# A change to a kernel

A Trainium2 kernel in raw Bass. Each change is traced through the code before it is run; then its result is given, and at the end why.

## The inputs

From the reference program:

~~~python
kernel_name = 'mk_cond_resid_d4_seqx_r2_3679d4'
~~~

The reference program's inputs, by name, type and shape:

~~~text
x: float32 [2, 2048, 512]
condB_zX: float32 [2]
condB_zY: float32 [2]
condB_zR: float32 [2]
itok_B_0_3: int32 [2]
itok_B_0_30: int32 [2]
itok_B_0_2: int32 [2]
L1_cond_lora_A: float32 [4, 16, 512]
L1_cond_lora_B: float32 [4, 512, 16]
L1_cond_lang_embed: float32 [4, 512]
L2_cond_W: float32 [32, 512, 512]
L2_cond_b: float32 [32, 512]
L3_cond_W1: float32 [512, 128]
L3_cond_b1: float32 [128]
L3_cond_v: float32 [128]
~~~

## The kernel

This version passes the check below. Parts that the changes do not touch are left out, as marked.

~~~python
from contextlib import ExitStack
import numpy as np
import concourse.bass as bass
from concourse import mybir
F32 = mybir.dt.float32
F32R = mybir.dt.float32r
I32 = mybir.dt.int32
ALU = mybir.AluOpType
ACT = mybir.ActivationFunctionType
AX_X = mybir.AxisListType.X
P = 128
NEG = -1.0e30
def fused_layers(nc, x, z_x, z_y, z_r, lang_ids, cat_ids, prompt_ids, lora_a, lora_b, lang_embed,
                 cat_w, cat_b, w1, b1, v, out):
    BATCH, S, D = x.shape
    RANK = lora_a.shape[1]
    ATT = w1.shape[1]
    KC = D // P
    T = 4
    ROWS = P * T
    GROUPS = S // ROWS
    NG = BATCH * GROUPS
    NBLK = S // P
    NHALF = T // 2
    assert (KC, NBLK, RANK, ATT) == (4, 16, 16, P) and T == KC
    with ExitStack() as ctx:
        def sb(name, shape, dt=F32):
            return ctx.enter_context(nc.sbuf_tensor(name, shape, dt))
        def sem(name):
# ... lines 30 to 36 stand in the diff
        row_no = sb("row_no", [P, NBLK], I32)
        row_nof = sb("row_nof", [P, NBLK])
        zs = sb("zs", [P, 3, BATCH])
        coef = sb("coef", [P, 2, BATCH])
        pid_i = sb("pid_i", [P, BATCH], I32)
# ... lines 42 to 46 left out
        count = sb("count", [P, BATCH, NBLK])
# ... lines 48 to 53 left out
        diagb = sb("diagb", [NBLK, NBLK])
# ... lines 55 to 61 stand in the diff
        e_lo = sb("e_lo", [P, NBLK], F32R)
        bmb = sb("bmb", [P, NBLK])
        zc = sb("zc", [P, NBLK])
        rz = sb("rz", [P, BATCH, NBLK])
# ... lines 66 to 68 left out
        at = [(nc.sbuf_base + 63) // 64 * 64]
# ... lines 70 to 74 left out
        def over(name, shape, dt, where, end):
            assert where + int(np.prod(shape[1:])) * 4 <= end
            return nc.alloc_sbuf_tensor_at(name, shape, dt, offset=where)
        (y0, y_at), (y1, _) = [sb_at(f"y{i}", [P, T + 2, D + 2]) for i in range(2)]
        y = [y0, y1]
        quad = [sb_at(f"quad{i}", [P, NHALF, D])[0] for i in range(2)]
        lap, _ = sb_at("lap", [P, NHALF, D])
        (x1a, x1_at), (x1b, _) = [sb_at(f"x1_{i}", [P, NHALF, D]) for i in range(2)]
        x1 = [x1a, x1b]
        (xh0, xt0_at), (xl0, _) = sb_at("xt_hi0", [P, KC, ROWS], F32R), sb_at("xt_lo0", [P, KC, ROWS], F32R)
        (xh1, xt1_at), (xl1, _) = sb_at("xt_hi1", [P, KC, ROWS], F32R), sb_at("xt_lo1", [P, KC, ROWS], F32R)
        xt_hi, xt_lo = [xh0, xh1], [xl0, xl1]
        xt_end = at[0]
        g_hi, g_lo, gw_hi, gw_lo, g_at = [], [], [], [], []
# ... lines 89 to 94 left out
        a_st, _ = sb_at("a_st", [P, D], F32R)
        b_st, _ = sb_at("b_st", [P, D], F32R)
        g_end = at[0]
        w1_sb, _ = sb_at("w1_sb", [P, KC, ATT])
        c_st = [sb_at(f"c_st{b}", [64, D], F32R)[0] for b in range(BATCH)]
# ... lines 100 to 106 stand in the diff
        a_raw = [x3[:, 20 + b, :] for b in range(BATCH)]
# ... lines 108 to 110 left out
        vec_rows = x3[0:BATCH * KC + 2, 17, 128:256]
        pool_tmp = x3[:, 17, 256:384]
        below, above = x3[:, 16, 0:P], x3[:, 16, P:2 * P]
        sel_f = x3[:, 16, 2 * P:4 * P].rearrange("p (i m) -> p i m", i=2)
        cbias = [x3[:, 14 + b, :] for b in range(BATCH)]
# ... lines 116 to 123 left out
        ot = [ot_all[:, i, :] for i in range(4)]
# ... lines 125 to 134 stand in the diff
        ph1 = over("ph1", [P, NBLK, P], F32R, g_at[1], g_end)
        pl1 = over("pl1", [P, NBLK, P], F32R, g_at[1] + 4 * row, g_end)
        us1 = over("us1", [P, NBLK, P], F32R, g_at[1] + 8 * row, g_end)
        ph, pl, us = [ph0, ph1], [pl0, pl1], [us0, us1]
        banks = [ctx.enter_context(nc.psum_tensor(f"bank{i}", [P, 512], F32)) for i in range(8)]
        main_ps, pre_ps, tr_ps, sc_ps, misc = banks[0:3], banks[3], banks[4:6], banks[6], banks[7]
        nm_ps = [misc, tr_ps[1]]
        z_ps = tr_ps[0]
        sum_ps = pre_ps
# ... lines 144 to 151 stand in the diff
        out_stored = [sem(f"out_stored{i}") for i in range(4)]
        pool_step = sem("pool_step")
        zeroed = sem("zeroed")
        consts_made = sem("consts_made")
        masks_made = sem("masks_made")
        pads_made = sem("pads_made")
        dve_step = sem("dve_step")
# ... lines 159 to 175 left out
        piece_hi = sem("piece_hi")
        piece_dve = sem("piece_dve")
        piece_act = sem("piece_act")
        g_split = sem("g_split")
        soft_pe = sem("soft_pe")
        soft_dve = sem("soft_dve")
        e_made = sem("e_made")
        e_split = sem("e_split")
        ew_made = sem("ew_made")
# ... lines 185 to 192 stand in the diff
        xl_dve = sem("xl_dve")
        xl_pool = sem("xl_pool")
        sums_made = sem("sums_made")
        cs_hi = sem("cs_hi")
        cs_made = sem("cs_made")
# ... lines 198 to 204 stand in the diff
        def count_of(mine, upto):
            return sum(1 for m in range(upto + 1) if mine(m))
# ... lines 207 to 215 left out
        def low_by_pool(blk):
            return blk in POOL_LOWS
        def wait_low(eng, blk):
            if low_by_pool(blk):
# ... lines 220 to 232 stand in the diff
        def y_count(n):
            return 16 * sum(y_loads(m) for m in range(n % 2, n + 1, 2))
        def wait_low_buffer(eng, blk):
# ... lines 236 to 242 left out
            else:
                eng.wait_ge(main_made, T * NG)
        def low_part(eng, blk):
            q = blk % NBLK
# ... lines 247 to 252 stand in the diff
            def load_group(n):
# ... lines 254 to 284 left out
            def load_weights(b):
                cat = sp.value_load(idx[0:1, b:b + 1], min_val=0, max_val=cat_w.shape[0] - 1)
                lang = sp.value_load(idx[0:1, BATCH + b:BATCH + b + 1], min_val=0, max_val=lora_a.shape[0] - 1)
                if b:
                    wait_piece_read(sp, PIECES * (b - 1) + 9)
                    sp.wait_ge(g_split, (KC + 1) * b)
                sp.dma_start(wg, cat_w[bass.ds(cat, 1)].rearrange("a (c p) o -> p (a c) o", p=P)
                             ).then_inc(w_loaded[b], 16)
                sp.dma_start(b_raw[b], lora_b[bass.ds(lang, 1)].rearrange("a (c p) r -> p (a c) r", p=P)
                             ).then_inc(w_loaded[b], 16)
                if b == 0:
                    sp.wait_ge(zeroed, 1)
                for i in range(4):
                    sp.dma_start(a_raw[b][32 * i:32 * i + RANK, :],
                                 lora_a[bass.ds(lang, 1)].rearrange("a r d -> (a r) d")
                                 ).then_inc(w_loaded[b], 16)
                sp.dma_start(b_bc[b], cat_b[bass.ds(cat, 1)].to_broadcast([P, D])).then_inc(w_loaded[b], 16)
            def load_embed(b):
# ... lines 303 to 316 stand in the diff
            for n in range(4, NG):
                load_group(n)
        @block.gpsimd
        def _(pool):
            steps = [0]
            def step(ins):
                steps[0] += 1
                ins.then_inc(pool_step, 1)
            def link(ins):
                step(ins)
                pool.wait_ge(pool_step, steps[0])
# ... lines 328 to 335 left out
                                    base=0, pattern=[[-1, P]], channel_multiplier=1))
# ... lines 337 to 343 stand in the diff
                                 y[n % 2][:, 1:T + 1, 2:D:D - 3]).then_inc(pads_made, 1)
            pads(0)
            step(pool.memset(below, 0.0))
# ... lines 347 to 352 stand in the diff
            step(pool.affine_select(out=above, in_=above, compare_op=ALU.is_ge, fill=1.0,
                                    base=0, pattern=[[1, P]], channel_multiplier=-1))
            pads(1)
            step(pool.affine_select(out=rep[:].rearrange("q (a m) -> q a m", m=NBLK),
                                    in_=rep[:].rearrange("q (a m) -> q a m", m=NBLK),
                                    compare_op=ALU.not_equal, fill=1.0,
# ... lines 359 to 365 stand in the diff
            link(pool.tensor_tensor(kind[:, 2, :], kind[:, 0, :], kind[:, 1, :], ALU.add))
# ... lines 367 to 375 left out
            for b in range(BATCH):
                link(pool.tensor_scalar(count[:, b, :], row_nof[:], count_ab[:, 0, b:b + 1], count_ab[:, 1, b:b + 1],
                                        ALU.mult, ALU.add))
                for m, parts, w in ((mask[:, b, :], ((below, 0), (ident, 1), (above, 2)), P),
                                    (bm[:, b, :], ((below, 0), (ident, NEG), (above, 2)), n),
                                    (bmt[:, b, :], ((below, 2), (ident, NEG), (above, 0)), n)):
                    for i, (c, by) in enumerate(parts):
# ... lines 383 to 385 left out
                        if i:
# ... lines 387 to 416 stand in the diff
                    act.wait_ge(coef_made, 1)
                act.wait_ge(pads_made, n + 1)
                if n:
                    act.wait_ge(l0_step, 10 * (n - 1) + 5 * (h + 1))
                act.activation(quad[h][:], y[n % 2][:, 1 + NHALF * h:1 + NHALF * (h + 1), 1:D + 1],
                               ACT.Identity, bias=coef[:, 1, b:b + 1], scale=coef[:, 0, b:b + 1]
                               ).then_inc(quad_made, 1)
            def split_hi(n, c):
                act.wait_ge(transposed, KC * n + c + 1)
                if n >= 2:
                    act.wait_ge(main_made, T * (n - 1))
                act.activation(xt_hi[n % 2][:, c, :], tr_ps[c % 2][:], ACT.Copy).then_inc(hi_made, 1)
# ... lines 429 to 485 left out
            def high_part(blk):
# ... lines 487 to 489 left out
                if blk >= NBLK:
                    act.wait_ge(pooled, blk - NBLK + 1)
                wait_x3(act, blk)
                act.activation(xh[:, q, :], x3[:, blk, :], ACT.Copy).then_inc(xh_made, 1)
# ... lines 494 to 511 stand in the diff
                if b:
# ... lines 513 to 522 stand in the diff
                               ).then_inc(out_act, 1)
# ... lines 524 to 553 stand in the diff
                        for q in range(4 * k, 4 * k + 4):
# ... lines 555 to 578 stand in the diff
                end_block(q)
        @block.tensor
        def _(pe):
            def piece(b, i):
# ... lines 583 to 620 left out
            def turn_chunk(n, c):
                if c == 0:
                    pe.wait_ge(l0_step, 10 * (n + 1))
                k = KC * n + c
                if k >= 2:
                    pe.wait_ge(lo_made, k - 1)
                rows = tr_ps[c % 2][:].rearrange("d (p t) -> d t p", t=T)
                for t in range(T):
                    m = pe.transpose(rows[:, t, :], x1[t // NHALF][:, t % NHALF, c * P:(c + 1) * P], ident[:])
                m.then_inc(transposed, 1)
# ... lines 631 to 646 left out
            def main_block(n, k):
                b, i, blk = n // GROUPS, n % 2, T * n + k
# ... lines 649 to 660 stand in the diff
            def score_group(n):
                pe.wait_ge(tanh_made, n + 1)
                if n == GROUPS:
                    pe.wait_ge(soft_dve, 1)
# ... lines 665 to 668 left out
            def soft_turn(b):
# ... lines 670 to 672 left out
                pe.transpose(misc[0:NBLK, 0:P], sc[:, b, :], ident[:]).then_inc(soft_pe, 1)
            def soft_spread(b):
                pe.wait_ge(soft_dve, 3 * b + 2)
# ... lines 676 to 707 stand in the diff
                    pe.wait_ge(ew_made, 8 * (b + 1))
                    if b == 0:
                        pe.wait_ge(tanh_made, NG)
# ... lines 711 to 715 left out
# ... lines 716 to 738 stand in the diff
            piece(0, 0)
            for c in range(KC):
# ... lines 741 to 758 stand in the diff
# ... lines 759 to 761 left out
                    if n == NG - 2:
# ... lines 763 to 766 left out
                        elif k == 3:
# ... lines 768 to 796 stand in the diff
            def link(ins):
                chain[0] += 1
                ins.then_inc(dve_step, 1)
                dve.wait_ge(dve_step, chain[0])
# ... lines 801 to 809 left out
            def piece(b, i):
# ... lines 811 to 824 left out
                elif i == 11:
                    dve.wait_ge(piece_hi, 7 * b + 7)
# ... lines 827 to 839 stand in the diff
# ... lines 840 to 860 left out
            def split_lo(n, c):
                dve.wait_ge(hi_made, KC * n + c + 1)
                if n >= 2:
                    dve.wait_ge(main_made, T * (n - 1))
                dve.tensor_tensor(xt_lo[n % 2][:, c, :], tr_ps[c % 2][:], xt_hi[n % 2][:, c, :].bitcast(F32),
                                  ALU.subtract).then_inc(lo_made, 1)
            def soft_take(b):
                dve.wait_ge(score_made, GROUPS * (b + 1))
                dve.tensor_copy(sc[:, b, :], sc_ps[:, b * NBLK:(b + 1) * NBLK]).then_inc(soft_dve, 1)
            def soft_scan(b):
                dve.wait_ge(soft_pe, 3 * b + 1)
                if b == 0:
# ... lines 873 to 878 stand in the diff
                chain[0] += 1
                link(dve.tensor_tensor_scan(pmx[:, 1:P + 1], s16[:], s16[:], NEG, ALU.max, ALU.max))
                dve.tensor_scalar(diagb[:], ident[0:NBLK, 0:NBLK], pmx[:, P:P + 1], None, ALU.mult
                                  ).then_inc(dve_step, 1)
# ... lines 883 to 885 left out
            def soft_max(b):
# ... lines 887 to 892 left out
                link(dve.scalar_tensor_tensor(mrow[:], sfx[:, 1:P + 1], pen[0:NBLK, 2, b:b + 1], mrow[:],
                                              ALU.add, ALU.max))
# ... lines 895 to 910 stand in the diff
                if k >= 2:
                    dve.wait_ge(wt_lo, 2 * (k - 1))
                p = pu[:, j % 2, 0, :, :]
                for i in range(4):
                    dve.scalar_tensor_tensor(p[:, i, :], nm_ps[j % 2][:, i * P:(i + 1) * P],
                                             sc[:, b, 4 * j + i:4 * j + i + 1], mask[:, b, :], ALU.add, ALU.add)
# ... lines 917 to 933 stand in the diff
                dve.tensor_tensor(us[b][64:P, c, :], pu[64:P, j % 2, 1, :, :], us[b][64:P, c, :].bitcast(F32),
                                  ALU.subtract).then_inc(wt_lo, 1)
                dve.tensor_tensor(pl[b][:, c, :], pu[:, j % 2, 0, :, :], ph[b][:, c, :].bitcast(F32), ALU.subtract
                                  ).then_inc(wt_lo, 1)
            def sums_lo(b):
                dve.wait_ge(cs_hi, b + 1)
                for s in (32, 96):
                    m = dve.tensor_tensor(cs[s:s + 32, :], sum_ps[s:s + 32, :], cs[s:s + 32, :].bitcast(F32),
# ... lines 942 to 1001 stand in the diff
                        if k == 0:
                            soft_scan(0)
                        elif k == 1:
# ... lines 1005 to 1042 stand in the diff
                end_block(q)
        @block.sync
        def _(sp):
            for blk in range(BATCH * NBLK):
                b, q = divmod(blk, NBLK)
                wait_out(sp, blk)
                sp.dma_start(out[b, q * P:(q + 1) * P, :], ot[blk % 4]).then_inc(out_stored[blk % 4], 16)
# ... lines 1050 to 1055 stand in the diff
        "L1_cond_lora_B", "L1_cond_lang_embed", "L2_cond_W", "L2_cond_b", "L3_cond_W1", "L3_cond_b1", "L3_cond_v"]
def kernel(**inputs):
# ... lines 1058 to 1061 left out
    for name in _INS:
        a = np.ascontiguousarray(inputs[name])
        arrays[f"in_{name}"] = a
        args.append(nc.dram_tensor(f"in_{name}", a.shape, mybir.dt.from_np(a.dtype), kind="ExternalInput").ap())
    shape = tuple(inputs["x"].shape)
    args.append(nc.dram_tensor("out", shape, F32, kind="ExternalOutput").ap())
# ... lines 1068 to 1070 left out
~~~

## The check

Each version is built for the chip and then run in the instruction-level simulator with its race detector on. The run must end, and the outputs must be finite and agree with the reference within bounds. A version can fail by a data race, a semaphore race, a deadlock, NaN or inf, wrong values, a read of memory that it has not written, or a refusal by the build. The simulator fills memory that was never written with NaN and refuses most reads of bytes that still belong to an earlier tile.

## Change 1, to the kernel above

~~~diff
--- before.py
+++ after.py
@@ -30,7 +30,7 @@
             return ctx.enter_context(nc.semaphore(name))
         x3 = sb("x3", [P, BATCH * NBLK, D])
         ident = sb("ident", [P, P])
-        ident_r = sb("ident_r", [NBLK, NBLK], F32R)
+        pick = sb("pick", [32 + NBLK, NBLK], F32R)
         ones = sb("ones", [P, P])
         rep = sb("rep", [NBLK, P])
         sel = sb("sel", [P, 2, P], F32R)
@@ -55,7 +55,9 @@
         xb16 = sb("xb16", [NBLK, NBLK])
         tmp16 = sb("tmp16", [NBLK, NBLK])
         be = sb("be", [NBLK, 1])
-        zb = sb("zb", [NBLK, 1])
+        e_quad = sb("e_quad", [P, P])
+        zb = sb("zb", [P, BATCH, 2], F32R)
+        ones_r = sb("ones_r", [P, 2], F32R)
         esub = sb("esub", [P, NBLK])
         e_f = sb("e_f", [P, NBLK])
         e_hi = sb("e_hi", [P, NBLK], F32R)
@@ -100,7 +102,7 @@
         ct, _ = sb_at("ct", [P, KC])
         pbias, _ = sb_at("pbias", [P, BATCH])
         h_t, _ = sb_at("h_t", [P, ROWS])
-        assert at[0] <= nc.sbuf_usable_end, at[0]
+        assert at[0] <= nc.sbuf_usable_end, at[0] - nc.sbuf_usable_end
         wg = x3[:, 24:24 + KC, :]
         gt = x3[:, 28:28 + KC, :]
         l1w = [x3[:, 22 + b, :].rearrange("p (c m) -> p c m", c=KC) for b in range(BATCH)]
@@ -125,10 +127,10 @@
         spare = y_at + NBLK * row
         small = []
         for name, w, dt in (("s16", P, F32), ("pmx", P + 1, F32), ("sfx", P + 1, F32), ("mrow", P, F32),
-                            ("nmh", P, F32R), ("nml", P, F32R)):
-            small.append(over(name, [NBLK, w], dt, spare, x1_at))
+                            ("nm_st", P, F32R)):
+            small.append(over(name, [32 + NBLK if name == "nm_st" else NBLK, w], dt, spare, x1_at))
             spare += (w * 4 + 31) // 32 * 32
-        s16, pmx, sfx, mrow, nmh, nml = small
+        s16, pmx, sfx, mrow, nm_st = small
         cs = over("cs", [P, D], F32R, g_at[0] + 8 * row, g_at[1])
         us0 = over("us0", [P, NBLK, P], F32R, g_at[0], g_at[1])
         pu = over("pu", [P, 2, 2, 4, P], F32, g_at[0] + 4 * row, g_at[0] + 8 * row)
@@ -144,8 +146,10 @@
         def piece_bank(b, i):
             if b:
                 return misc
-            return [misc, main_ps[0], main_ps[1], main_ps[2]][i % 4] if i < 6 else [misc, sc_ps][i % 2]
+            return [misc, main_ps[1], main_ps[2], sc_ps][i % 4] if i < 6 else [misc, sc_ps][i % 2]
         idx_loaded = sem("idx_loaded")
+        zs_loaded = sem("zs_loaded")
+        vec_loaded = sem("vec_loaded")
         small_loaded = sem("small_loaded")
         w_loaded = [sem(f"w_loaded{b}") for b in range(BATCH)]
         y_loaded = [sem(f"y_loaded{i}") for i in range(2)]
@@ -185,8 +189,11 @@
         nm_made = sem("nm_made")
         arg_made = sem("arg_made")
         exp_made = sem("exp_made")
+        e_spread = sem("e_spread")
+        zb_hi = sem("zb_hi")
+        zb_made = sem("zb_made")
         z_made = sem("z_made")
-        diag_made = sem("diag_made")
+        rz_made = sem("rz_made")
         wt_hi = sem("wt_hi")
         wt_lo = sem("wt_lo")
         xh_made = sem("xh_made")
@@ -198,7 +205,8 @@
         pooled = sem("pooled")
         out_act = sem("out_act")
         out_dve = sem("out_dve")
-        N_SMALL = 7 + BATCH
+        out_pool = sem("out_pool")
+        N_VEC = BATCH + 2
         N_WLOAD = 7
         PIECES = 13
         BY_ACT = (6, 7, 8, 9, 10, 12)
@@ -220,13 +228,18 @@
                 eng.wait_ge(xl_pool, count_of(low_by_pool, blk))
             else:
                 eng.wait_ge(xl_dve, count_of(lambda m: not low_by_pool(m), blk))
-        def ends_on_dve(blk):
-            return blk % 2 == 1
+        def shared_end(blk):
+            return blk in SHARED_ENDS
+        def wait_bank_taken(eng, blk):
+            if shared_end(blk):
+                eng.wait_ge(out_act, count_of(shared_end, blk))
+            else:
+                eng.wait_ge(out_dve, count_of(lambda m: not shared_end(m), blk))
         def wait_out(eng, blk):
-            if ends_on_dve(blk):
-                eng.wait_ge(out_dve, count_of(ends_on_dve, blk))
+            if shared_end(blk):
+                eng.wait_ge(out_pool, count_of(shared_end, blk))
             else:
-                eng.wait_ge(out_act, count_of(lambda m: not ends_on_dve(m), blk))
+                eng.wait_ge(out_dve, count_of(lambda m: not shared_end(m), blk))
         def y_loads(n):
             g = n % GROUPS
             return (3 if g == 0 else 1) + (3 if g == GROUPS - 1 else 1) + 1
@@ -247,6 +260,8 @@
             wait_low_buffer(eng, blk)
             eng.wait_ge(xh_made, blk + 1)
             return eng.tensor_tensor(xl[q], x3[:, blk, :], xh[:, q, :].bitcast(F32), ALU.subtract)
+        def turn_at(n):
+            return {2: (0, 1), 3: (2, 3)} if n == 0 else {0: (0, 1), 1: (2, 3)}
         block = ctx.enter_context(nc.Block())
         @block.sync
         def _(sp):
@@ -303,14 +318,17 @@
                 lang = sp.value_load(idx[0:1, BATCH + b:BATCH + b + 1], min_val=0, max_val=lora_a.shape[0] - 1)
                 sp.dma_start(vec_rows[b * KC:(b + 1) * KC, :],
                              lang_embed[bass.ds(lang, 1)].rearrange("a (c p) -> (a c) p", p=P)
-                             ).then_inc(small_loaded, 16)
+                             ).then_inc(vec_loaded, 16)
             sp.dma_start(idx[0:1, 0:BATCH], cat_ids.rearrange("(a n) -> a n", a=1)).then_inc(idx_loaded, 16)
             sp.dma_start(idx[0:1, BATCH:2 * BATCH], lang_ids.rearrange("(a n) -> a n", a=1)).then_inc(idx_loaded, 16)
             load_group(0)
             sp.wait_ge(idx_loaded, 32)
-            load_weights(0)
             for b in range(BATCH):
                 load_embed(b)
+            load_weights(0)
+            sp.dma_start(pid_i[:], prompt_ids.rearrange("(a n) -> a n", a=1).to_broadcast([P, BATCH])
+                         ).then_inc(small_loaded, 16)
+            sp.dma_start(w1_sb[:], w1.rearrange("(c p) a -> p c a", p=P)).then_inc(small_loaded, 16)
             for n in range(1, 4):
                 load_group(n)
             load_weights(1)
@@ -337,7 +355,9 @@
             for i, at_row in ((0, RANK), (0, 32 + RANK), (1, 0), (1, 32)):
                 link(pool.affine_select(out=sel_f[:, i, :], in_=sel_f[:, i, :], compare_op=ALU.not_equal, fill=1.0,
                                         base=-at_row, pattern=[[0, P]], channel_multiplier=1))
-            pool.memset(ones[:], 1.0).then_inc(consts_made, 1)
+            step(pool.memset(ones_r[:].bitcast(F32), 1.0))
+            link(pool.memset(ones[:], 1.0))
+            pool.engine_nop().then_inc(consts_made, 1)
             def pads(n):
                 pool.wait_ge(y_loaded[n % 2], y_count(n))
                 pool.tensor_copy(y[n % 2][:, 1:T + 1, 0:D + 2:D + 1],
@@ -347,6 +367,7 @@
             step(pool.memset(above, 0.0))
             step(pool.memset(rep[:], 0.0))
             step(pool.memset(ew[:].bitcast(F32), 0.0))
+            step(pool.memset(e_quad[:], 0.0))
             pool.wait_ge(pool_step, steps[0])
             step(pool.affine_select(out=below, in_=below, compare_op=ALU.is_ge, fill=1.0,
                                     base=0, pattern=[[-1, P]], channel_multiplier=1))
@@ -359,7 +380,7 @@
                                     base=0, pattern=[[0, P // NBLK], [-1, NBLK]], channel_multiplier=1))
             link(pool.iota(row_no[:], [[P, NBLK]], base=1, channel_multiplier=1))
             link(pool.tensor_copy(row_nof[:], row_no[:]))
-            pool.wait_ge(small_loaded, 16 * N_SMALL)
+            pool.wait_ge(small_loaded, 32)
             link(pool.tensor_copy(pidf[:], pid_i[:]))
             link(pool.tensor_scalar(kind[:, 0, :], pidf[:], 0.0, None, ALU.is_equal))
             link(pool.tensor_scalar(kind[:, 1, :], pidf[:], 1.0, None, ALU.is_equal))
@@ -387,30 +408,51 @@
                             link(pool.tensor_tensor(m, m, d, ALU.add))
                 pads(2 + b)
             pool.engine_nop().then_inc(masks_made, 1)
-            for n in range(2 + BATCH, NG):
+            def piece_low(b, i):
+                pool.wait_ge(piece_hi, 7 * b + i + 1)
+                if i == 1:
+                    pool.tensor_tensor(c_st[b][32:64, :], cbias[b][32:64, :], c_st[b][32:64, :].bitcast(F32),
+                                       ALU.subtract).then_inc(g_split, 1)
+                    pool.wait_ge(g_split, (KC + 1) * b + 1)
+                else:
+                    pool.tensor_tensor(g_lo[b][:, i - 2, :], wg[:, i - 2, :], g_hi[b][:, i - 2, :].bitcast(F32),
+                                       ALU.subtract).then_inc(g_split, 1)
+            for i in range(1, 6):
+                piece_low(1, i)
+                if i == 3:
+                    pads(2 + BATCH)
+            for n in range(3 + BATCH, NG):
                 pads(n)
             def weights_of_sums(b):
-                pool.wait_ge(e_split, 2 * (b + 1))
+                pool.wait_ge(e_split, b + 1)
                 if b:
                     pool.wait_ge(sums_made, b)
                 for i in range(4):
                     pool.tensor_copy(ew[:, 32 * i::P + 1], e_hi[:].bitcast(F32)).then_inc(ew_made, 1)
                     pool.tensor_copy(ew[:, 32 * i + NBLK::P + 1], e_lo[:].bitcast(F32)).then_inc(ew_made, 1)
-            for b in range(BATCH):
-                weights_of_sums(b)
-                for q in range(NBLK):
-                    if low_by_pool(b * NBLK + q):
-                        low_part(pool, b * NBLK + q).then_inc(xl_pool, 1)
+            def end_block(blk):
+                if shared_end(blk):
+                    pool.wait_ge(out_act, count_of(shared_end, blk))
+                    pool.tensor_tensor(ot[blk % 4], ot[blk % 4], x3[:, blk, :], ALU.add).then_inc(out_pool, 1)
+            weights_of_sums(0)
+            for q in range(NBLK):
+                end_block(q)
+                if q and low_by_pool(NBLK + q - 1):
+                    low_part(pool, NBLK + q - 1).then_inc(xl_pool, 1)
+                if q == 8:
+                    weights_of_sums(1)
+            if low_by_pool(2 * NBLK - 1):
+                low_part(pool, 2 * NBLK - 1).then_inc(xl_pool, 1)
+            for q in range(NBLK, 2 * NBLK):
+                end_block(q)
         @block.scalar
         def _(act):
-            for dst, src in ((zs[:, 0, :], z_x.rearrange("(a n) -> a n", a=1).to_broadcast([P, BATCH])),
-                             (zs[:, 1, :], z_y.rearrange("(a n) -> a n", a=1).to_broadcast([P, BATCH])),
-                             (zs[:, 2, :], z_r.rearrange("(a n) -> a n", a=1).to_broadcast([P, BATCH])),
-                             (vec_rows[BATCH * KC:BATCH * KC + 1, :], b1.rearrange("(a n) -> a n", a=1)),
-                             (vec_rows[BATCH * KC + 1:BATCH * KC + 2, :], v.rearrange("(a n) -> a n", a=1)),
-                             (pid_i[:], prompt_ids.rearrange("(a n) -> a n", a=1).to_broadcast([P, BATCH])),
-                             (w1_sb[:], w1.rearrange("(c p) a -> p c a", p=P))):
-                act.dma_start(dst, src).then_inc(small_loaded, 16)
+            for i, src in enumerate((z_x, z_y, z_r)):
+                act.dma_start(zs[:, i, :], src.rearrange("(a n) -> a n", a=1).to_broadcast([P, BATCH])
+                              ).then_inc(zs_loaded, 16)
+            for i, src in enumerate((b1, v)):
+                act.dma_start(vec_rows[BATCH * KC + i:BATCH * KC + i + 1, :], src.rearrange("(a n) -> a n", a=1)
+                              ).then_inc(vec_loaded, 16)
             def make_quad(n, h):
                 b = n // GROUPS
                 if n == 0 and h == 0:
@@ -494,18 +536,20 @@
             def soft_exp(b):
                 act.wait_ge(soft_dve, 3 * b + 3)
                 act.activation(e_f[:], esub[:], ACT.Exp).then_inc(e_made, 1)
+            def zb_parts(b):
+                act.wait_ge(soft_pe, 3 * b + 3)
+                act.activation(zb[:, b, :], misc[:, 0:2], ACT.Copy).then_inc(zb_hi, 1)
             def chunk_exp(b, j):
                 act.wait_ge(arg_made, 4 * b + j + 1)
-                for i in range(2):
+                for i in (1, 0):
                     t = pu[:, j % 2, i, :, :]
                     act.activation(t, t, ACT.Exp).then_inc(exp_made, 1)
-            def chunk_hi(b, j):
                 if b and j == 0:
                     act.wait_ge(main_made, T * NG)
                 c = slice(4 * j, 4 * j + 4)
+                act.wait_ge(exp_made, 8 * b + 2 * j + 1)
+                act.activation(us[b][:, c, :], pu[:, j % 2, 1, :, :], ACT.Copy).then_inc(wt_hi, 1)
                 act.wait_ge(exp_made, 8 * b + 2 * j + 2)
-                act.activation(us[b][:, c, :], pu[:, j % 2, 1, :, :], ACT.Copy).then_inc(wt_hi, 1)
-                act.wait_ge(diag_made, 4 * b + j + 1)
                 act.activation(ph[b][:, c, :], pu[:, j % 2, 0, :, :], ACT.Copy).then_inc(wt_hi, 1)
             def sums_hi(b):
                 act.wait_ge(sums_made, b + 1)
@@ -513,10 +557,11 @@
                     act.wait_ge(pooled, NBLK * b)
                 act.activation(cs[:], sum_ps[:], ACT.Copy).then_inc(cs_hi, 1)
             def end_block(blk):
-                if ends_on_dve(blk):
+                if not shared_end(blk):
                     return
                 b, q = divmod(blk, NBLK)
                 act.wait_ge(pooled, blk + 1)
+                act.wait_ge(rz_made, blk // 4 + 1)
                 if blk >= 4:
                     act.wait_ge(out_stored[blk % 4], 16 * (blk // 4))
                 act.activation(ot[blk % 4], main_ps[blk % 3][:], ACT.Copy, scale=rz[:, b, q:q + 1]
@@ -524,30 +569,31 @@
             make_quad(0, 0)
             make_quad(0, 1)
             build_cols(0)
+            make_quad(1, 0)
             piece(0, 0)
             for c in range(KC):
                 split_hi(0, c)
+            make_quad(1, 1)
             for i in range(1, 6):
                 piece(0, i)
-            make_quad(1, 0)
-            make_quad(1, 1)
-            make_quad(2, 0)
             for n in range(NG):
                 for k in range(T):
-                    if k < 2 and n + 1 < NG:
-                        split_hi(n + 1, 2 * k)
-                        split_hi(n + 1, 2 * k + 1)
                     if n == 0:
                         for i in LEAD_PIECES[k]:
                             piece(0, i)
-                    if k == 0 and n + 2 < NG:
+                    if n + 1 < NG and k in turn_at(n):
+                        for c in turn_at(n)[k]:
+                            split_hi(n + 1, c)
+                    if k == 0 and 1 <= n < NG - 2:
                         make_quad(n + 2, 1)
                     if k == 0 and n:
                         tanh(n)
-                    if 1 <= n < 4 and k < len(NEXT_PIECES[n - 1]):
+                    if 1 <= n < 4:
                         for i in NEXT_PIECES[n - 1][k]:
                             piece(1, i)
                     take_block(T * n + k)
+                    if n == 0 and k in (2, 3):
+                        make_quad(2, k - 2)
                     if k == T - 1 and n + 3 < NG:
                         make_quad(n + 3, 0)
                     if n == NG - 2:
@@ -555,24 +601,23 @@
                             high_part(q)
                         if k == 2:
                             soft_exp(0)
+                        if k == 3:
+                            zb_parts(0)
                     if n == NG - 1:
                         chunk_exp(0, k)
-                        if k:
-                            chunk_hi(0, k - 1)
                 if n == 0:
                     tanh(0)
                     build_cols(1)
-            chunk_hi(0, 3)
             sums_hi(0)
             soft_exp(1)
             for q in range(NBLK):
                 end_block(q)
+                if q == 2:
+                    zb_parts(1)
                 if q >= 1:
                     high_part(NBLK + q - 1)
-                if q % 3 == 1 and q // 3 < 4:
+                if q % 3 == 2 and q // 3 < 4:
                     chunk_exp(1, q // 3)
-                if q % 3 == 0 and 1 <= q // 3 <= 4:
-                    chunk_hi(1, q // 3 - 1)
             high_part(2 * NBLK - 1)
             sums_hi(1)
             for q in range(NBLK, 2 * NBLK):
@@ -649,12 +694,14 @@
                 if k == 0:
                     pe.wait_ge(lo_made, KC * (n + 1))
                     if n % GROUPS == 0:
-                        pe.wait_ge(g_split, (KC + 1) * (b + 1))
+                        pe.wait_ge(g_split, (KC + 1) * (b + 1) if n else 1)
                 if blk >= 3:
                     wait_x3(pe, blk - 3)
                 rows = slice(k * P, (k + 1) * P)
                 pe.matmul(main_ps[blk % 3][:], sel[0:64, 1, :], c_st[b][:], start=True, stop=False)
                 for c in range(KC):
+                    if blk == 0:
+                        pe.wait_ge(g_split, 2 + c)
                     m = three(main_ps[blk % 3][:], xt_hi[i][:, c, rows], xt_lo[i][:, c, rows],
                               g_hi[b][:, c, :], g_lo[b][:, c, :], False, c == KC - 1)
                 m.then_inc(main_made, 1)
@@ -676,32 +723,32 @@
                 pe.matmul(misc[:, 0:NBLK], ones[0:NBLK, :], diagb[:], start=True, stop=True)
                 pe.matmul(misc[:, NBLK:2 * NBLK], rep[:], xb16[:], start=True, stop=True).then_inc(soft_pe, 1)
             def soft_zb(b):
-                pe.wait_ge(e_made, b + 1)
+                pe.wait_ge(e_spread, b + 1)
                 pe.wait_ge(soft_dve, 3 * b + 3)
-                pe.matmul(misc[0:NBLK, 0:1], e_f[:], ones[:, 0:1], start=True, stop=True).then_inc(soft_pe, 1)
+                pe.matmul(misc[:, 0:2], e_quad[:], ones[:, 0:2], start=True, stop=True).then_inc(soft_pe, 1)
             def chunk_max(b, j):
                 if j == 0:
                     pe.wait_ge(soft_dve, 3 * b + 3)
-                if j < 2:
-                    pe.wait_ge(e_split, 2 * b + 1)
-                else:
+                    pe.wait_ge(zb_made, b + 1)
+                if 4 * b + j >= 2:
                     pe.wait_ge(arg_made, 4 * b + j - 1)
                 for k in range(4):
                     q = 4 * j + k
-                    o = nm_ps[j % 2][:, k * P:(k + 1) * P]
-                    one = ident_r[:, q:q + 1].to_broadcast([NBLK, P])
-                    pe.matmul(o, one, nmh[:], start=True, stop=False)
-                    m = pe.matmul(o, one, nml[:], start=False, stop=True)
+                    m = pe.matmul(nm_ps[j % 2][:, k * P:(k + 1) * P],
+                                  pick[:, q:q + 1].to_broadcast([32 + NBLK, P]), nm_st[:], start=True, stop=True)
                 m.then_inc(nm_made, 1)
             def chunk_sum(b, j):
-                pe.wait_ge(exp_made, 8 * b + 2 * j + 2)
-                if 4 * b + j:
-                    pe.wait_ge(diag_made, 4 * b + j)
-                for k in range(4):
-                    q = 4 * j + k
-                    o = z_ps[:, q:q + 1]
-                    pe.matmul(o, pu[:, j % 2, 0, k, :], ones[:, 0:1], start=True, stop=False)
-                    m = pe.matmul(o, pu[0:NBLK, j % 2, 1, k, :], zb[:], start=False, stop=True)
+                k = 4 * b + j
+                pe.wait_ge(wt_lo, 2 * (k + 1))
+                if j == 0:
+                    pe.wait_ge(zb_made, b + 1)
+                if k:
+                    pe.wait_ge(rz_made, k)
+                for q in range(4 * j, 4 * j + 4):
+                    o = z_ps[:, 2 * q:2 * q + 2]
+                    pe.matmul(o, ph[b][:, q, :], ones_r[:], start=True, stop=False)
+                    pe.matmul(o, pl[b][:, q, :], ones_r[:], start=False, stop=False)
+                    m = pe.matmul(o, us[b][:, q, :], zb[:, b, :], start=False, stop=True)
                 m.then_inc(z_made, 1)
             def sums(b, q):
                 if q == 0:
@@ -716,23 +763,36 @@
                 m = pe.matmul(sum_ps[:], lhs, xl[q], start=False, stop=(q == NBLK - 1))
                 if q == NBLK - 1:
                     m.then_inc(sums_made, 1)
-            def pool_block(b, q):
+            def pool_own(b, q):
                 blk = NBLK * b + q
-                if q % 4 == 0:
-                    pe.wait_ge(wt_lo, 2 * (4 * b + q // 4 + 1))
                 if blk < 3:
                     wait_x3(pe, BATCH * NBLK - 3 + (blk + 1) % 3)
                 else:
-                    wait_out(pe, blk - 3)
+                    wait_bank_taken(pe, blk - 3)
                 o = main_ps[blk % 3][:]
                 pe.matmul(o, ph[b][:, q, :], xh[:, q, :], start=True, stop=False)
                 pe.matmul(o, ph[b][:, q, :], xl[q], start=False, stop=False)
                 pe.matmul(o, pl[b][:, q, :], xh[:, q, :], start=False, stop=False)
+            def pool_others(b, q):
                 if q == 0:
                     pe.wait_ge(cs_made, b + 1)
-                pe.matmul(o, us[b][:, q, :], cs[:], start=False, stop=True).then_inc(pooled, 1)
+                pe.matmul(main_ps[(NBLK * b + q) % 3][:], us[b][:, q, :], cs[:], start=False, stop=True
+                          ).then_inc(pooled, 1)
+            def pool_blocks(b, between):
+                chunk_sum(b, 0)
+                for q in range(3):
+                    pool_own(b, q)
+                for q in range(3):
+                    pool_others(b, q)
+                between(2)
+                for q in range(3, NBLK):
+                    if q % 4 == 0:
+                        chunk_sum(b, q // 4)
+                    pool_own(b, q)
+                    pool_others(b, q)
+                    between(q)
             pe.wait_ge(consts_made, 1)
-            pe.wait_ge(small_loaded, 16 * N_SMALL)
+            pe.wait_ge(vec_loaded, 16 * N_VEC)
             pe.transpose(tr_ps[0][:, 0:BATCH * KC + 2], vec_rows, ident[0:BATCH * KC + 2, 0:BATCH * KC + 2]
                          ).then_inc(vec_rows_turned, 1)
             pe.wait_ge(vec_made, 1)
@@ -741,18 +801,19 @@
                 turn_chunk(0, c)
             for i in range(1, 6):
                 piece(0, i)
+            pe.wait_ge(small_loaded, 32)
             for n in range(NG):
                 if n:
                     pre_group(n)
                 for k in range(T):
                     main_block(n, k)
-                    if k < 2 and n + 1 < NG:
-                        turn_chunk(n + 1, 2 * k)
-                        turn_chunk(n + 1, 2 * k + 1)
                     if n == 0:
                         for i in LEAD_PIECES[k]:
                             piece(0, i)
-                    if 1 <= n < 4 and k < len(NEXT_PIECES[n - 1]):
+                    if n + 1 < NG and k in turn_at(n):
+                        for c in turn_at(n)[k]:
+                            turn_chunk(n + 1, c)
+                    if 1 <= n < 4:
                         for i in NEXT_PIECES[n - 1][k]:
                             piece(1, i)
                     if n == 1 and k == 0:
@@ -768,29 +829,23 @@
                             soft_zb(0)
                     if n == NG - 1:
                         chunk_max(0, k)
-                        if k:
-                            chunk_sum(0, k - 1)
                 if n == 0:
                     pre_group(0)
-            chunk_sum(0, 3)
             for q in range(NBLK):
                 sums(0, q)
                 if q == 4:
                     soft_turn(1)
                 if q == 10:
                     soft_spread(1)
-            for q in range(NBLK):
-                pool_block(0, q)
-                if q == 0:
+            def between(q):
+                if q == 2:
                     soft_zb(1)
-                if q % 3 == 1 and q // 3 < 4:
-                    chunk_max(1, q // 3)
-                if q % 3 == 0 and 1 <= q // 3 <= 4:
-                    chunk_sum(1, q // 3 - 1)
+                if q % 3 == 1 and q // 3 - 1 < 4:
+                    chunk_max(1, q // 3 - 1)
+            pool_blocks(0, between)
             for q in range(NBLK):
                 sums(1, q)
-            for q in range(NBLK):
-                pool_block(1, q)
+            pool_blocks(1, lambda q: None)
         @block.vector
         def _(dve):
             chain = [0]
@@ -827,13 +882,13 @@
                     m = dve.tensor_tensor(gw_lo[b][:].rearrange("p c a -> p (c a)"), src[:],
                                           gw_hi[b][:].rearrange("p c a -> p (c a)").bitcast(F32), ALU.subtract)
                 m.then_inc(piece_dve, 1)
-            def piece_low(b, i):
-                dve.wait_ge(piece_hi, 7 * b + i + 1)
+            def piece_low(i):
+                dve.wait_ge(piece_hi, i + 1)
                 if i == 1:
-                    dve.tensor_tensor(c_st[b][32:64, :], cbias[b][32:64, :], c_st[b][32:64, :].bitcast(F32),
+                    dve.tensor_tensor(c_st[0][32:64, :], cbias[0][32:64, :], c_st[0][32:64, :].bitcast(F32),
                                       ALU.subtract).then_inc(g_split, 1)
                 else:
-                    dve.tensor_tensor(g_lo[b][:, i - 2, :], wg[:, i - 2, :], g_hi[b][:, i - 2, :].bitcast(F32),
+                    dve.tensor_tensor(g_lo[0][:, i - 2, :], wg[:, i - 2, :], g_hi[0][:, i - 2, :].bitcast(F32),
                                       ALU.subtract).then_inc(g_split, 1)
             def stencil(n, h, o):
                 b = n // GROUPS
@@ -873,6 +928,7 @@
                     dve.wait_ge(masks_made, 1)
                     link(dve.memset(pmx[:, 0:1], NEG))
                     link(dve.memset(sfx[:, P:P + 1], NEG))
+                    link(dve.memset(nm_st[:].bitcast(F32), 0.0))
                 link(dve.tensor_copy(s16[:], misc[0:NBLK, 0:P]))
                 dve.tensor_tensor_scan(sfx[:, P - 1::-1], s16[:, P - 1::-1], s16[:, P - 1::-1], NEG,
                                        ALU.max, ALU.max).then_inc(dve_step, 1)
@@ -895,16 +951,26 @@
                 link(dve.scalar_tensor_tensor(mrow[:], s16[:], pen[0:NBLK, 1, b:b + 1], mrow[:], ALU.add, ALU.max))
                 if b:
                     dve.wait_ge(nm_made, 4 * b)
-                link(dve.tensor_scalar(nmh[:], mrow[:], -1.0, None, ALU.mult))
-                dve.scalar_tensor_tensor(nml[:], mrow[:], -1.0, nmh[:].bitcast(F32), ALU.mult, ALU.subtract
-                                         ).then_inc(soft_dve, 1)
+                link(dve.tensor_scalar(nm_st[0:NBLK, :], mrow[:], -1.0, None, ALU.mult))
+                dve.scalar_tensor_tensor(nm_st[32:32 + NBLK, :], mrow[:], -1.0, nm_st[0:NBLK, :].bitcast(F32),
+                                         ALU.mult, ALU.subtract).then_inc(soft_dve, 1)
             def soft_split(b):
-                dve.wait_ge(soft_pe, 3 * b + 3)
-                dve.tensor_copy(zb[:], misc[0:NBLK, 0:1]).then_inc(e_split, 1)
+                dve.wait_ge(e_made, b + 1)
+                if b:
+                    dve.wait_ge(soft_pe, 3 * b)
+                dve.tensor_copy(e_quad[:].rearrange("p (g m) -> p g m", g=4)[:, :, 0:NBLK],
+                                e_f[:].rearrange("p (o m) -> p o m", o=1).to_broadcast([P, 4, NBLK])
+                                ).then_inc(e_spread, 1)
                 if b:
                     dve.wait_ge(ew_made, 8 * b)
                 link(dve.tensor_copy(e_hi[:], e_f[:]))
                 dve.tensor_tensor(e_lo[:], e_f[:], e_hi[:].bitcast(F32), ALU.subtract).then_inc(e_split, 1)
+            def zb_lows(b):
+                dve.wait_ge(zb_hi, b + 1)
+                for i in (32, 96):
+                    m = dve.tensor_tensor(zb[i:i + 32, b, :], misc[i:i + 32, 0:2], zb[i:i + 32, b, :].bitcast(F32),
+                                          ALU.subtract)
+                m.then_inc(zb_made, 1)
             def chunk_args(b, j):
                 dve.wait_ge(nm_made, 4 * b + j + 1)
                 k = 4 * b + j
@@ -917,17 +983,11 @@
                 dve.tensor_tensor(pu[:, j % 2, 1, :, :], nm_ps[j % 2][:].rearrange("p (q i) -> p q i", q=4),
                                   bmb[:, 4 * j:4 * j + 4].rearrange("p (q o) -> p q o", o=1).to_broadcast([P, 4, P]),
                                   ALU.add).then_inc(arg_made, 1)
-            def chunk_diag(b, j):
+            def chunk_rz(b, j):
                 dve.wait_ge(z_made, 4 * b + j + 1)
                 c = slice(4 * j, 4 * j + 4)
-                link(dve.tensor_tensor(zc[:, c], z_ps[:, c], count[:, b, c], ALU.mult))
-                dve.reciprocal(rz[:, b, c], zc[:, c]).then_inc(dve_step, 1)
-                chain[0] += 1
-                p = pu[:, j % 2, 0, :, :]
-                for i in range(4):
-                    m = dve.scalar_tensor_tensor(p[:, i, :], ident[:], zc[:, 4 * j + i:4 * j + i + 1], p[:, i, :],
-                                                 ALU.mult, ALU.add)
-                m.then_inc(diag_made, 1)
+                link(dve.tensor_tensor(zc[:, c], z_ps[:, 8 * j:8 * j + 8:2], count[:, b, c], ALU.mult))
+                dve.reciprocal(rz[:, b, c], zc[:, c]).then_inc(rz_made, 1)
             def chunk_lo(b, j):
                 c = slice(4 * j, 4 * j + 4)
                 dve.wait_ge(wt_hi, 2 * (4 * b + j) + 2)
@@ -942,60 +1002,71 @@
                                           ALU.subtract)
                 m.then_inc(cs_made, 1)
             def end_block(blk):
-                if not ends_on_dve(blk):
+                b, q = divmod(blk, NBLK)
+                if q % 4 == 0:
+                    chunk_rz(b, q // 4)
+                if shared_end(blk):
                     return
-                b, q = divmod(blk, NBLK)
                 dve.wait_ge(pooled, blk + 1)
+                dve.wait_ge(rz_made, blk // 4 + 1)
                 if blk >= 4:
                     dve.wait_ge(out_stored[blk % 4], 16 * (blk // 4))
-                dve.tensor_scalar(ot[blk % 4], main_ps[blk % 3][:], rz[:, b, q:q + 1], None, ALU.mult
-                                  ).then_inc(out_dve, 1)
+                dve.scalar_tensor_tensor(ot[blk % 4], main_ps[blk % 3][:], rz[:, b, q:q + 1], x3[:, blk, :],
+                                         ALU.mult, ALU.add).then_inc(out_dve, 1)
             def low(blk):
                 if not low_by_pool(blk):
                     low_part(dve, blk).then_inc(xl_dve, 1)
-            dve.wait_ge(small_loaded, 16 * N_SMALL)
+            dve.wait_ge(zs_loaded, 48)
             link(dve.tensor_scalar(coef[:, 0, :], zs[:, 2, :], -1.0, None, ALU.mult))
             link(dve.tensor_tensor(z_sum[:], zs[:, 0, :], zs[:, 1, :], ALU.add))
             link(dve.tensor_scalar(z_sum[:], z_sum[:], -2.0, 1.0, ALU.mult, ALU.add))
             dve.tensor_tensor(coef[:, 1, :], z_sum[:], zs[:, 2, :], ALU.add).then_inc(coef_made, 1)
+            dve.wait_ge(consts_made, 1)
+            link(dve.tensor_copy(sel[:], sel_f))
+            link(dve.memset(pick[:].bitcast(F32), 0.0))
+            link(dve.tensor_copy(pick[0:NBLK, :], ident[0:NBLK, 0:NBLK]))
+            link(dve.tensor_copy(pick[32:32 + NBLK, :], ident[32:32 + NBLK, 32:32 + NBLK]))
+            for o in range(4):
+                stencil(0, 0, o)
             dve.wait_ge(vec_rows_turned, 1)
             dve.tensor_copy(vec[:], tr_ps[0][:, 0:BATCH * KC + 2]).then_inc(vec_made, 1)
-            dve.wait_ge(consts_made, 1)
-            link(dve.tensor_copy(sel[:], sel_f))
-            link(dve.tensor_copy(ident_r[:], ident[0:NBLK, 0:NBLK]))
-            for o in range(5):
-                stencil(0, 0, o)
+            stencil(0, 0, 4)
+            for o in range(3):
+                stencil(0, 1, o)
             build_lhs(0)
-            for o in range(5):
+            for o in range(3, 5):
                 stencil(0, 1, o)
             piece(0, 0)
-            for c in range(2):
+            for c in range(KC):
                 split_lo(0, c)
-            for i in range(1, 6):
+            piece(0, 1)
+            for i in range(2, 6):
                 piece(0, i)
-                piece_low(0, i)
-                if i in (2, 3):
-                    split_lo(0, i)
+                piece_low(i - 1)
+            piece_low(5)
             for h in range(2):
                 for o in range(5):
                     stencil(1, h, o)
             for n in range(NG):
                 ops = [(h, o) for h in range(2) for o in range(5)] if n + 2 < NG else []
                 for k in range(T):
-                    for _ in range((3, 1, 3, 3)[k]):
-                        if ops:
-                            stencil(n + 2, *ops.pop(0))
-                    if k < 2 and n + 1 < NG:
-                        split_lo(n + 1, 2 * k)
-                        split_lo(n + 1, 2 * k + 1)
                     if n == 0:
                         for i in LEAD_PIECES[k]:
                             piece(0, i)
-                    if 1 <= n < 4 and k < len(NEXT_PIECES[n - 1]):
+                    if 1 <= n < 4:
                         for i in NEXT_PIECES[n - 1][k]:
-                            piece(1, i)
-                            if 1 <= i < 6:
-                                piece_low(1, i)
+                            if i == 0:
+                                piece(1, i)
+                    for _ in range((0, 0, 0, 2)[k] if n == 0 else (3, 1, 3, 3)[k]):
+                        if ops:
+                            stencil(n + 2, *ops.pop(0))
+                    if n + 1 < NG and k in turn_at(n):
+                        for c in turn_at(n)[k]:
+                            split_lo(n + 1, c)
+                    if 1 <= n < 4:
+                        for i in NEXT_PIECES[n - 1][k]:
+                            if i:
+                                piece(1, i)
                     if n == GROUPS and k == 0:
                         soft_take(0)
                     if n == NG - 2:
@@ -1005,38 +1076,36 @@
                             soft_max(0)
                         elif k == 3:
                             soft_split(0)
-                        if k == 3:
                             for q in range(4):
                                 low(q)
+                            zb_lows(0)
                     if n == NG - 1:
-                        if k == 0:
-                            for q in range(4, 12):
-                                low(q)
+                        if k:
+                            chunk_lo(0, k - 1)
                         chunk_args(0, k)
-                        if k:
-                            chunk_diag(0, k - 1)
-                            chunk_lo(0, k - 1)
+                        for q in range(4 + 3 * k, 7 + 3 * k):
+                            low(q)
                         if k == 2:
                             soft_take(1)
                 if n == 0:
+                    while ops:
+                        stencil(2, *ops.pop(0))
                     build_lhs(1)
-            chunk_diag(0, 3)
             chunk_lo(0, 3)
-            for q in range(12, NBLK):
-                low(q)
             soft_scan(1)
             soft_max(1)
             sums_lo(0)
             soft_split(1)
             for q in range(NBLK):
                 end_block(q)
+                if q == 2:
+                    zb_lows(1)
                 if q:
                     low(NBLK + q - 1)
-                if q % 3 == 1 and q // 3 < 4:
-                    chunk_args(1, q // 3)
-                if q % 3 == 0 and 1 <= q // 3 <= 4:
-                    chunk_diag(1, q // 3 - 1)
-                    chunk_lo(1, q // 3 - 1)
+                if q % 3 == 1 and 1 <= q // 3 <= 4:
+                    chunk_args(1, q // 3 - 1)
+                if q % 3 == 0 and 2 <= q // 3 <= 5:
+                    chunk_lo(1, q // 3 - 2)
             low(2 * NBLK - 1)
             sums_lo(1)
             for q in range(NBLK, 2 * NBLK):
@@ -1050,6 +1119,7 @@
             for i in range(4):
                 sp.wait_ge(out_stored[i], 16 * (BATCH * NBLK // 4))
 POOL_LOWS = tuple(range(17, 32, 2))
+SHARED_ENDS = (2, 6, 10, 14)
 LEAD_PIECES = [(6, 7), (8, 9), (10, 11), (12,)]
 NEXT_PIECES = [[(0,), (1,), (2,), (3,)], [(4,), (5,), (6,), (7,)], [(8,), (9,), (10, 11), (12,)]]
 _INS = ["x", "condB_zX", "condB_zY", "condB_zR", "itok_B_0_3", "itok_B_0_30", "itok_B_0_2", "L1_cond_lora_A",
~~~

### Trace

1. Hunks in diff order.
 - Buffers: `ident_r` becomes `pick` [48,16]; new `e_quad` [P,P], `ones_r`; `zb` becomes [P,BATCH,2] F32R; `nmh`/`nml` become `nm_st` [48,P].
 - `piece_bank` rotation changes; new semaphores `zs_loaded`, `vec_loaded`, `e_spread`, `zb_hi`, `zb_made`, `rz_made`, `out_pool`; `diag_made` is gone.
 - `SHARED_ENDS` (2, 6, 10, 14) replaces the odd/even split; `wait_bank_taken` and `turn_at` are added.
 - SP: embeds before weights, `pid_i` and `w1_sb` moved to SP.
 - Pool: `ones_r`, `e_quad` memsets, `piece_low(1, i)`, a reordered tail with `end_block`.
 - Act: loads, `zb_parts`, `chunk_exp` fused with `chunk_hi`, new trip numbers.
 - PE: `soft_zb`, `chunk_max`, `chunk_sum` on `ph`/`pl`/`us`, `pool_own`/`pool_others`, `between`.
 - DVE: `soft_split`, `zb_lows`, `chunk_rz`, residual added in `end_block`, new trip numbers.

2. Loads. Is each total right? `zs_loaded` gets three increments of 16, and DVE waits 48. `vec_loaded` gets `b1`, `v` and two embeds, 64, against `16 * N_VEC` with `N_VEC = BATCH + 2` = 4. `small_loaded` gets `pid_i` and `w1_sb`, 32, and both readers wait 32. All three wait for the full sum, which is the only value that the Trainium skill's DMA page says means all data landed. Closed.

3. `pick` and `nm_st`. Are all 48 rows written? `pick` is memset on all rows, then rows 0-15 and 32-47 are copied from the diagonal of `ident`. `nm_st` is memset in `soft_scan(0)`, then rows 0-15 and 32-47 are written in `soft_max`. Rows 16-31 are zero in both. The second write takes both inputs from quadrant 0. The product gives hi + lo. Closed.

4. `nm_st` overlay: `small` starts 32768 bytes above `y_at`, takes 512+544+544+512+512 = 2624 bytes, less than before. It lies over `lap`, whose last stencil, `stencil(7, ...)`, runs at n = 5 on DVE, before `soft_scan(0)` at n = 6. Closed.

5. `zb`. `misc[:, 0:2] = e_quad.T @ ones` gives the block sums in rows 32g+0..15 and zeros in 32g+16..31. Act writes the rounded value to all rows; `zb_lows` rewrites rows 32-63 and 96-127 as remainders, after `zb_hi`. `us` is hi in rows 0-63 and lo in 64-127, so the product has all four terms. `chunk_max` at j = 0 waits `zb_made` before it reuses `misc`. Closed.

6. `piece_low` for b = 1 now runs on Pool. Is the read of `cbias[1]` (x3 block 15) ordered before Act writes block 15? Pool waits `g_split` 6 after it, then reaches `pads(4)`; Act waits `pads_made` 5 in `make_quad(4, 0)` at n = 1, k = 3, before its take of block 15. `pads(4)` needs `piece_hi` 11, which Act gives in `piece(1, 3)` at n = 1, k = 3, ahead of `make_quad(4, 0)`. No cycle there.

7. n = 0 stencils. Act's `make_quad(3, 0)` at k = 3 waits `l0_step` 25. DVE does two ops of `stencil(2)` at k = 3 and the rest in `while ops`; these need the quads of group 2, made just before `make_quad(3, 0)`. Closed.

8. n = 7. Can the lows inside the loop block DVE when `wait_low_buffer` asks `main_made` 32? `chunk_args(0, k)` precedes them; `chunk_max(0, 2)` needs only `arg_made` 1, so PE reaches `main_block(7, 3)`. The printed waits close this.

9. Batch 0 pooling, streams by hand. Act per trip q: `end_block(q)`; at q = 2 `zb_parts(1)`; for q >= 1 `high_part(NBLK + q - 1)`; `if q % 3 == 2 and q // 3 < 4: chunk_exp(1, q // 3)`.
 - q = 0: nothing (block 0 is not shared).
 - q = 1: `high_part(16)`, so `xh_made` = 17.
 - q = 2: `end_block(2)`, `zb_parts(1)`, `high_part(17)`, so `xh_made` = 18, then `chunk_exp(1, 0)`, whose first line is `act.wait_ge(arg_made, 4 * b + j + 1)`, that is 5.
 - q = 3: `high_part(18)`, which would make `xh_made` 19.

10. DVE per trip: `end_block(q)`; at q = 2 `zb_lows(1)`; `if q: low(NBLK + q - 1)`; `if q % 3 == 1 and 1 <= q // 3 <= 4: chunk_args(1, q // 3 - 1)`.
 - q = 1: `low(16)`, needs `xh_made` 17, met. No args, since q // 3 = 0.
 - q = 2: `zb_lows(1)`, met by Act's q = 2. `low(17)` belongs to Pool.
 - q = 3: `low(18)`. `POOL_LOWS` holds odd numbers from 17, so 18 is DVE's; `low_part` has `eng.wait_ge(xh_made, blk + 1)`, that is 19.
 - q = 4: `chunk_args(1, 0)`, the fifth `arg_made`.

11. Is there another source of the fifth `arg_made`? The increment stands at the end of `chunk_args`, one per chunk, and batch 0 supplies four at n = 7, k = 0..3. PE's wait `4 * b + j - 1` agrees with one per chunk. Is there another source of `xh_made` 19? It comes only from `high_part`: sixteen at n = 6, then one per Act trip. Neither exists.

12. So Act at q = 2 waits for DVE's trip 4; DVE at trip 3 waits for Act's trip 3. Both waits precede, on their own in-order streams, the increments that would release the other. The old numbering paired them: Act at q = 1 ran `high_part(16)` then `chunk_exp(1, 0)`, and DVE at q = 1 ran `low(16)` then `chunk_args(1, 0)`. The change moved DVE's args three trips later (q = 4, 7, 10, 13) and Act's exponentials only one (2, 5, 8, 11).

13. Could the streams miss this by failing earlier? PE's `between(2)` gives `soft_zb(1)`, `e_spread` 2 comes from `soft_split(1)` before the DVE loop, and `between` is never called with q = 1, so no `chunk_max(1, -1)` arises. PE's `chunk_max(1, 0)` at q = 4 does not help, since DVE cannot reach its consumer.

14. Remaining places. `rz_made` increments once per four blocks and gates both ends and the next `chunk_sum`. For the `SHARED_ENDS` blocks `ot[2]` goes Act, Pool, store, with waits on `out_act` and `out_pool`. Closed.

15. Ranking: the cycle of steps 9 to 12 follows from static program order, so it is certain on every schedule; nothing printed before it shows a race or bad value. The forecast is a hang in the batch 0 pooling loop, with Act on `arg_made` 5 and DVE on `xh_made` 19.

Verdict before the run: it deadlocks (chance of passing: 3 in 100).

### Result

The version deadlocked.

~~~text
DeadlockException: Deadlock detected!
simulate(): machine quiescent with 28 timeline(s) still parked — deadlock:
  core 0 I-2020: parked on SemWait { wait: SyncWait { sync_type: semaphore, id: 162, ant_name: Some("out_dve"), wait_mode: sem_ge_imm, wait_value: Some(4), wait_reg: None }, receive_overhead_ns: 29 }
  core 0 I-2858: parked on SemWait { wait: SyncWait { sync_type: semaphore, id: 154, ant_name: Some("xh_made"), wait_mode: sem_ge_imm, wait_value: Some(19), wait_reg: None }, receive_overhead_ns: 7 }
[cut]
~~~

## Trying a fix

Steps 9 to 12 found this fault. The message's `xh_made` 19 is DVE's `low(18)` in trip 3; `out_dve` 4 is the follow-on wait for block 4. Act's partner wait, `arg_made` 5, falls in the cut part. The repair moves each `chunk_exp(1, j)` one trip behind its `chunk_args(1, j)`.

~~~diff
--- before.py
+++ after.py
@@ -617,6 +617,6 @@
                 if q >= 1:
                     high_part(NBLK + q - 1)
-                if q % 3 == 2 and q // 3 < 4:
-                    chunk_exp(1, q // 3)
+                if q % 3 == 2 and 1 <= q // 3 <= 4:
+                    chunk_exp(1, q // 3 - 1)
             high_part(2 * NBLK - 1)
             sums_hi(1)
~~~

PE's maxima and DVE's arguments fall in trips 4, 7, 10, 13, the exponentials now in 5, 8, 11, 14, and `chunk_lo` in 6, 9, 12, 15. `high_part(18)` in Act's trip 3 then has no wait on DVE's later arguments. All four chunks still run once, and no count or buffer changes. The open risk is a race or wrong value that the stop hid, in batch 1 or in left-out lines. Chance of passing: 87 in 100.

The patched version passed the check.

The run confirms that the deadlock is gone and that no second fault shows under the check; the patched version was not run on a chip. The patch cures the fault: `chunk_exp(1, j)` now stands where its arguments can already be reached. It takes back no part of the change. The printed loops show no other pairing to mend.

## Why change 1 failed

The rule comes from the code: each engine runs its own stream in order, so a wait must not stand before an increment that its releaser needs.

Before the change, Act called `chunk_exp` and DVE called `chunk_args` at the same q. Act's `high_part` came first in that trip, so Act had given the `xh_made` that DVE's `low` needed before it waited for the arguments.

A chip would hang too (not run): the Trainium skill's hang page names unsatisfiable semaphore waits as a cause.

The trace in hindsight. The forecast was right, and by the real cause: steps 9 to 12 decided it, and their counts recount correctly. Step 4 is false in part: "It lies over `lap`" omits that two y tiles (2 × 12336) and two quads (2 × 4096) already make 32864, so a start at 32768 falls at least 96 bytes inside `quad1`. The same stencils finish with it first, so the closure stands. That step also leaned on the left-out bodies of `row` and `sb_at`, and step 8 on the left-out condition in `wait_low_buffer`. The patched version keeps both places and passes, which settles these doubts for the checker only.

To carry over. When a change shifts the trip numbers of work shared between in-order loops, write each engine's waits and increments per trip, and check that the producer can reach each increment without needing one that the waiting engine gives only after that wait.
